# A change to a kernel

A Trainium2 kernel in raw Bass. Each change is traced through the code before it is run; then its result is given, and at the end why.

## The inputs

From the reference program:

~~~python
kernel_name = 'mk_decoder_postln_d1_seqx_r4_95dfd9'
~~~

The reference program's inputs, by name, type and shape:

~~~text
x: float32 [16, 256, 512]
ctx_2048: float32 [16, 256, 512]
L0_attn_Wq: float32 [512, 512]
L0_attn_Wk: float32 [512, 512]
L0_attn_Wv: float32 [512, 512]
L0_attn_Wo: float32 [512, 512]
L0_attn_bo: float32 [512]
L0_attn_lq1: float32 [16]
L0_attn_lq2: float32 [16]
L0_attn_lk1: float32 [16]
L0_attn_lk2: float32 [16]
L0_xattn_decay: float32 [1, 16, 1]
L0_ffn_W_fc: float32 [2048, 512]
L0_ffn_W_proj: float32 [512, 2048]
~~~

## The kernel

This version passes the check below. Parts that the changes do not touch are left out, as marked.

~~~python
import itertools
from contextlib import ExitStack
import concourse.bass as bass
from concourse import mybir
import numpy as np
F32 = mybir.dt.float32
F32R = mybir.dt.float32r
BF16 = mybir.dt.bfloat16
I32 = mybir.dt.int32
ALU = mybir.AluOpType
ACT = mybir.ActivationFunctionType
AX = mybir.AxisListType.X
P = 128
B, S, D = 16, 256, 512
T = B * S
SB = 512
NSB = T // SB
TT = SB // P
KC = D // P
H = 16
HD = D // H
QD = HD // 2
LANES = P // H
G = SB // LANES
HID = 2048
HC = HID // P
WGROUP = 64
FMAX = float(np.finfo(np.float32).max)
FEPS = float(np.finfo(np.float32).eps)
LN_EPS = 1e-5
LAM_INIT = 0.8 - 0.6 * float(np.exp(-0.3 * 12))
QSCALE = float(QD) ** -0.5
SCAN_SCALE = 2.0 ** -20
SCAN_CLAMP = 2.0 ** 59
SCAN_VAR_MAX = FMAX / D * SCAN_SCALE ** 2
RSQRT_MAGIC = 1597463007.0
def at(i, per, k):
    return i * per + k
def lane_slot(t):
    return (t % 4) * 2 + t // 4
def later(i):
    return not (isinstance(i, int) and i == 0)
# ... lines 43 to 49 stand in the diff
    wo_scr = nc.dram_tensor("wo_scr", [2, P, KC, D], F32, kind="Internal").ap()
    d_scr = nc.dram_tensor("d_scr", [P, 4, G // 4 * H], F32, kind="Internal").ap()
    w1_scr = nc.dram_tensor("w1_scr", [NSB, P, 2 * D], F32, kind="Internal").ap()
    w2_scr = nc.dram_tensor("w2_scr", [NSB, P, 2 * D], F32, kind="Internal").ap()
    with ExitStack() as stack:
# ... lines 55 to 62 stand in the diff
                spot[r] = region[r]
        def sb(r, name, shape, dt):
            size = int(np.prod(shape[1:])) * (2 if dt == BF16 else 4)
            where = spot[r]
            spot[r] += (size + 31) // 32 * 32
            return nc.alloc_sbuf_tensor_at(name, shape, dt, offset=where)
        ident = sb("s", "ident", [P, P], F32)
        ones = sb("s", "ones", [P, 1], F32)
        lvec = sb("s", "lvec", [P, 4, QD], F32)
        lprod = sb("s", "lprod", [P, 2, QD], F32)
        lsum = sb("s", "lsum", [P, 2], F32)
        lexp = sb("s", "lexp", [P, 2], F32)
        lam = sb("s", "lam", [P, 1], F32)
        row_max = sb("s", "row_max", [P, 2, G // 2], F32)
        row_sum = sb("s", "row_sum", [P, 2, G // 2], F32)
        row_inv = sb("s", "row_inv", [P, 2, G // 2], F32)
        o_ms = sb("s", "o_ms", [P, G], F32)
        o_rs = sb("s", "o_rs", [P, G], F32)
        blk = sb("s", "blk", [P, P], BF16)
        spot_s = spot["s"]
        gscale = sb("s", "gscale", [P, 2 * D], BF16)
        spot["s"] = spot_s
        late_sq = sb("s", "late_sq", [P, SB], F32)
        neg_half = sb("s", "neg_half", [P, TT], F32)
        three_halves = sb("s", "three_halves", [P, G], F32)
        pt1 = sb("s", "pt1", [P, G], F32)
        pt2 = sb("s", "pt2", [P, G], F32)
        stats = sb("s", "stats", [P, TT, 6], F32)
        o_stats = sb("s", "o_stats", [P, TT, 6], F32)
        moments = sb("s", "moments", [P, TT, 2], F32)
        ln_x = sb("s", "ln_x", [P, TT], F32)
        ln_rs = sb("s", "ln_rs", [P, TT], F32)
        h_ms = sb("s", "h_ms", [P, TT], F32)
        h_rs = sb("s", "h_rs", [P, TT], F32)
        dec = sb("s", "dec", [P, KC], F32)
        wh = sb("x", "wh", [P, 3, KC, D], F32R)
        wl = sb("x", "wl", [P, 3, KC, D], F32R)
        xth = sb("x", "xth", [P, 2, KC, SB], F32R)
        spot_x = spot["x"]
# ... lines 102 to 119 stand in the diff
        spot["c"] += G * H * 4
        wo_lo = sb("c", "wo_lo", [P, KC, D], F32R)
        spot["c"] -= KC * D * 4
        wo_raw = sb("c", "wo_raw", [P, KC, D], F32)
        wo_hi = sb("c", "wo_hi", [P, KC, D], F32R)
        restart()
        woh = sb("x", "woh", [P, KC, D], F32R)
        wol = sb("x", "wol", [P, KC, D], F32R)
        spot_x = spot["x"]
        ot = sb("x", "ot", [P, KC, SB], F32)
        spot["x"] = spot_x
        otl = sb("x", "otl", [P, KC, SB], F32R)
        oth = sb("x", "oth", [P, KC, SB], F32R)
        late = sb("x", "late", [P, 4, G // 2, 2 * H], F32)
        spot["x"] -= 4 * G * H * 4
        dbd_q = sb("x", "dbd_q", [P, LANES, G // 4, H], F32)
        spot_x = spot["x"]
        late_dt = sb("x", "late_dt", [P, G, H], F32)
        spot["x"] = spot_x
        vo = sb("x", "vo", [P, HD, G], F32)
        xb = sb("x", "xb", [P, TT, D], F32)
        x2n = sb("x", "x2n", [P, TT, D], F32)
        cx = sb("x", "cx", [P, KC, SB], F32)
        x2h = sb("x", "x2h", [P, KC, SB], F32R)
        bob = sb("x", "bob", [P, D], F32)
# ... lines 145 to 151 stand in the diff
        h_sq = sb("c", "h_sq", [P, 2, SB], F32)
        h_acc = sb("c", "h_acc", [P, SB], F32)
        x2c = sb("c", "x2c", [P, TT, D], F32)
        res = sb("c", "res", [P, TT, D], F32)
        spot["c"] -= G * H * 4
        late_neg = sb("c", "late_neg", [P, G // 2, 2 * H], F32)
        ps_f = stack.enter_context(nc.psum_tensor("ps_f", [P, 2, 512], F32))
        ps_s = stack.enter_context(nc.psum_tensor("ps_s", [P, 4, 512], F32))
        ps_o = stack.enter_context(nc.psum_tensor("ps_o", [P, 512], F32))
        ps_t = stack.enter_context(nc.psum_tensor("ps_t", [P, 512], F32))
        id_set = sem("id_set")
        const_ok = sem("const_ok")
        lam_ld, lam_step, lam_exp = sem("lam_ld"), sem("lam_step"), sem("lam_exp")
        wraw_ld = [sem(f"wraw_ld{m}") for m in range(4)]
        wtr_hi, wtr_lo, wo_wr = (sem(n) for n in ("wtr_hi", "wtr_lo", "wo_wr"))
        zeroed = sem("zeroed")
        passed = sem("passed")
        xa_ld = sem("xa_ld")
        wq_part = [sem(f"wq_part{k}") for k in range(KC - 1)]
# ... lines 171 to 177 stand in the diff
        d_wr, dbd_q_ld = sem("d_wr"), sem("dbd_q_ld")
        s_ps = sem("s_ps")
        s_neg, s_y, s_add, s_max, s_cap = (sem(n) for n in ("s_neg", "s_y", "s_add", "s_max", "s_cap"))
        s_sub, s_exp, s_sum = sem("s_sub"), sem("s_exp"), sem("s_sum")
        s_inv, s_p1, s_p2, s_diff = sem("s_inv"), sem("s_p1"), sem("s_p2"), sem("s_diff")
        av_ps = sem("av_ps")
        av_cp, av_sq = sem("av_cp"), sem("av_sq")
        o_red = sem("o_red")
        o_seed, o_root = sem("o_seed"), sem("o_root")
        n_root, m_root, m2_root = sem("n_root"), sem("m_root"), sem("m2_root")
        o_done = sem("o_done")
        o_rdy = sem("o_rdy")
        wt_ld = sem("wt_ld")
        wt_b, wt_sg = sem("wt_b"), sem("wt_sg")
        wt_ps = sem("wt_ps")
        wt_gs, wt_pn = sem("wt_gs"), sem("wt_pn")
        wt_md, wt_qs = sem("wt_md"), sem("wt_qs")
        wt_wr = sem("wt_wr")
        wo_ld, bo_ld, dec_ld = (sem(n) for n in ("wo_ld", "bo_ld", "dec_ld"))
        w1_ld = [sem(f"w1_ld{n}") for n in range(2)]
        w2_ld = [sem(f"w2_ld{n}") for n in range(2)]
        ot_ld, xb_ld, cx_ld = sem("ot_ld"), sem("xb_ld"), sem("cx_ld")
        ot_hi, ot_lo = sem("ot_hi"), sem("ot_lo")
        xb_bias = sem("xb_bias")
        cx_sq = sem("cx_sq")
        scanned = sem("scanned")
        rs_ps = sem("rs_ps")
        op_ps = sem("op_ps")
        y_done, y_st = sem("y_done"), sem("y_st")
        n_step = sem("n_step")
        x1_done = sem("x1_done")
        z_done, z_cap, z_st = sem("z_done"), sem("z_cap"), sem("z_st")
        x2_done = sem("x2_done")
# ... lines 211 to 235 left out
        LATE = NSB - 1
        def is_late(i):
            return isinstance(i, int) and i == LATE
        def mix_bank(i, c):
            return ps_t[:] if is_late(i) else ps_o[:]
        def o_tile(i):
            return vo if is_late(i) else o_sb
        def o_squares(i):
            return late_sq if is_late(i) else o_sq
# ... lines 245 to 248 left out
        def half(r):
            return slice(r * D, (r + 1) * D)
        def proj_bank(i, t):
            return ps_o[:] if later(i) else (ps_f[:, 0, :], ps_f[:, 1, :], ps_t[:], ps_o[:])[t]
# ... lines 253 to 260 left out
                body(h * 2, 0, True, True)
                body(h * 2 + 1, 1, True, True)
            body(NSB - 2, 0, True, True)
            body(NSB - 1, 1, True, True)
        LAG = 3
        AT_CTX = [0, 1, 2, 3]
        AT_PROJ = [2, 3, 4, 5]
        AT_SCAN = [7, 8, 9, 10]
        AT_OUT = 9
        LATE_CLEAN = {1: 1, 6: 2, 9: 3}
        LATE_SHIFT = {0: 0, 4: 1, 11: 2}
        LATE_EXP = {(0, 1): 0, (0, 5): 1, (0, 13): 2, (1, 0): 3}
        LATE_SECOND = {1: (0,), 2: (1, 3)}
        LATE_MIX = {(2, 11): 0, (3, 1): 1, (3, 4): 2, (4, 1): 3}
        LATE_ORDER = (0, 2, 1, 3)
        def phase_b(eng, body):
            body(0, True, False, True)
            for i in range(1, NSB - 2):
                body(i, True, True, True)
            body(NSB - 2, True, True, False)
            body(NSB - 1, False, True, False)
        block = stack.enter_context(nc.Block())
        @block.sync
        def _(sp):
            def wo_write():
                sp.wait_ge(wtr_hi, 16)
                sp.wait_ge(wtr_lo, 16)
                for part in range(2):
                    sp.dma_start(wo_scr[part], (wo_hi, wo_lo)[part][:].bitcast(F32)).then_inc(wo_wr, 16)
            def hold(*waits):
                for n, (signal, value) in enumerate(waits):
                    if n and not isinstance(value, int):
                        sp.sem_inc(passed, 1)
# ... lines 294 to 322 stand in the diff
                for t in lanes:
                    sp.dma_start(dbd[H * t:H * (t + 1), t, :, :],
                                 dt[H * t:H * (t + 1), :, :]).then_inc(dbd_ld, 16)
            def o_write(i):
                hold((o_done, at(i, 4, 4)))
                sp.dma_start(o_scr[i].rearrange("t (a e) g -> (t a) e g", e=HD), o_tile(i)[:]).then_inc(o_wr, 16)
            def late_spill():
                sp.wait_ge(d_tr, LATE + 1)
# ... lines 331 to 337 stand in the diff
                                 v_scr[LATE, t].rearrange("(h e) g -> h e g", e=HD)).then_inc(v2_ld, 16)
            def dbd_q_load(c):
                if c == 0:
                    sp.wait_ge(zeroed, 3)
                else:
                    sp.wait_ge(av_ps, at(LATE, 16, 4 * c))
                for t in range(LANES):
                    sp.dma_start(dbd_q[H * t:H * (t + 1), t, :, :].rearrange("p g h -> p (g h)"),
                                 d_scr[H * t:H * (t + 1), c, :]).then_inc(dbd_q_ld, 16)
            def x_load(i, par):
                hold((f_ps, at(i - 1, 12, 0)) if later(i - 1) else (xa_ld, 16))
                sp.dma_start(x_raw[:, par, :, :], xt_in[i]).then_inc(xa_ld, 16)
            def cx_load(i):
                sp.dma_start(cx[:], ctx_in[i]).then_inc(cx_ld, 16)
            def w_load(i, u):
                if u:
                    hold((wt_wr, at(i, 32, 16)))
                    sp.dma_start(w_in[:].rearrange("p (r d) -> p r d", d=D), proj_in[i]).then_inc(wt_ld, 16)
                    return
                if later(i):
                    hold((wt_wr, at(i, 32, 0)))
                sp.dma_start(w_in[:].rearrange("p (k n) -> p k n", k=KC), fc_in[i]).then_inc(wt_ld, 16)
            def w_write(i, u):
                hold((wt_qs, at(i, 4, 2 * u + 2)))
                sp.dma_start((w1_scr, w2_scr)[u][i], w_in[:]).then_inc(wt_wr, 16)
            def qkvo_load(m):
                sp.dma_start(weight_raw(m), w_qkvo[m]).then_inc(wraw_ld[m], 16)
            for k in range(KC):
                sp.dma_start(w_raw[:, 0, k, :], w_qkvo[0, :, k, :]).then_inc((*wq_part, wraw_ld[0])[k], 16)
                sp.dma_start(x_raw[:, 0, k, :], xt_in[0, :, k, :]).then_inc((*x_part, xa_ld)[k], 16)
            qkvo_load(1)
            w_load(0, 0)
# ... lines 370 to 372 left out
            for n, l in enumerate((lq1, lk1, lq2, lk2)):
                sp.dma_start(lvec[:, n, :], l.rearrange("(a n) -> a n", a=1).to_broadcast([P, QD])).then_inc(lam_ld, 16)
# ... lines 375 to 378 left out
            def body(i, par, do_2, do_1):
                if isinstance(i, int) and i == NSB - 1:
                    hold((f_ps, at(i, 12, 0)))
                    cx_load(0)
                    sp.dma_start(xb[:], x_t[0]).then_inc(xb_ld, 16)
                elif later(i):
                    x_load(i + 1, 1 - par)
                if do_2:
                    dbd_load(i - 2)
                if later(i):
                    w_write(i - 1, 1)
                    w_load(i, 0)
                if do_1:
                    second_half_load(i - 1)
                if do_1:
                    v2_load(i - 1)
                w_write(i, 0)
                w_load(i, 1)
                first_half_load(i)
                if not later(i):
                    wo_write()
                if do_2:
                    o_write(i - 2)
            phase_a(sp, body)
            def ot_load(i):
                for c in range(KC):
                    sp.dma_start(ot[:, c, :].rearrange("p (t g) -> p t g", g=G),
                                 o_scr[i, :, c * P:(c + 1) * P, :].rearrange("t p g -> p t g")).then_inc(ot_ld, 16)
            def w1_load(n):
                part = slice(n * NSB // 2, (n + 1) * NSB // 2)
                sp.dma_start(w1[:, part, :, :].rearrange("p i k n -> p i (k n)").bitcast(F32),
                             w1_scr[part].rearrange("i p n -> p i n")).then_inc(w1_ld[n], 16)
            def w2_load(n):
                part = slice(n * NSB // 2, (n + 1) * NSB // 2)
                sp.dma_start(w2[:, n * HC // 2:(n + 1) * HC // 2, :].rearrange("p (i r) d -> p i (r d)", r=2).bitcast(F32),
                             w2_scr[part].rearrange("i p n -> p i n")).then_inc(w2_ld[n], 16)
            dbd_load(NSB - 2, range(0, LANES, 2))
            hold((f_ps, at(NSB, 12, 0)), (wo_wr, 32), (o_wr, 16))
# ... lines 417 to 423 stand in the diff
            hold((av_ps, at(NSB - 1, 16, 0)), (wt_wr, at(NSB, 32, 0)))
            w2_load(0)
            hold((op_ps, TT))
            ot_load(1)
            hold((s_ps, at(NSB, 16, 0)))
            w1_load(0)
            w1_load(1)
            w2_load(1)
            hold((rs_ps, TT))
            cx_load(1)
            hold((x2_done, TT))
            sp.dma_start(xb[:], x_t[1]).then_inc(xb_ld, 16)
            o_write(NSB - 2)
            def body_b(i, prep, fin):
                if i == 2:
                    late_spill()
                    dbd_q_load(0)
                if i == 3:
                    dbd_q_load(2)
                    dbd_q_load(3)
                if prep:
                    hold((op_ps, at(i, TT, 2 * TT)), (o_wr, at(i, 16, 48)))
                    ot_load(i + 2)
                if fin:
                    hold((o2_done, at(i, TT, 0)))
                    sp.dma_start(out_t[i - 1], res[:]).then_inc(out_wr, 16)
                if prep:
                    hold((rs_ps, at(i, TT, 2 * TT)))
                    cx_load(i + 2)
                    hold((x2_done, at(i, TT, 2 * TT)))
                    sp.dma_start(xb[:], x_t[i + 2]).then_inc(xb_ld, 16)
                if i == 2:
                    dbd_q_load(1)
                if i == 4:
                    o_write(LATE)
# ... lines 459 to 462 left out
            body_b(NSB - 1, False, True)
            for t in (0, 2):
                hold((o2_done, at(NSB - 1, TT, t + 2)))
                sp.dma_start(out_t[NSB - 1][:, t:t + 2, :], res[:, t:t + 2, :]).then_inc(out_wr, 16)
            sp.wait_ge(out_wr, 16 * (NSB + 1))
        @block.tensor
        def _(pe):
            pe.wait_ge(id_set, 2)
            def project(i, n, par):
                if n >= 2 or later(i):
                    pe.wait_ge(f_ev, at(i, 12, n - 1))
                if n == 0 and later(i):
                    pe.wait_ge(xt_lo, at(i, KC, KC))
                cols = slice((n % 4) * P, (n % 4 + 1) * P)
                for k in range(KC):
                    if n % 4 == 0 and not later(i):
                        pe.wait_ge(wtr_lo, n + k + 1)
                    for w, xx in ((wh, xth), (wh, xtl), (wl, xth)):
                        last = nc.tensor.matmul(ps_f[:, n % 2, :], w[:, n // 4, k, cols], xx[:, par, k, :],
                                                start=(k == 0 and xx is xth and w is wh),
                                                stop=(k == KC - 1 and w is wl))
                last.then_inc(f_ps, 1)
            def scores(i, c, first, end):
                if first == 0:
                    if c % 2 == 0:
                        pe.wait_ge(qbd_ld, at(i, 256, 128 * (c // 2 + 1)))
                    if c == 0:
                        pe.wait_ge(k2_ld, at(i, 16, 16))
                    if c >= 2 or later(i):
                        pe.wait_ge(s_y, at(i, 4, c - 1))
                for n in range(first, end):
                    gq, j = n // 4, n % 4
# ... lines 495 to 501 stand in the diff
            def mix(i, c, first, end):
                if first == 0:
                    if c == 0:
                        pe.wait_ge(dbd_ld, at(i, 128, 128))
                        pe.wait_ge(v2_ld, at(i, 128, 128))
                        pe.wait_ge(wt_gs, at(i + 1, 4, 4))
                    if c >= 1 or later(i):
                        pe.wait_ge(av_cp, at(i, 4, c))
                for n in range(first, end):
                    gq, jj = n // 4, n % 4
                    b8, b7 = jj // 2, jj % 2
                    last = nc.tensor.matmul(mix_bank(i, c)[32 * jj:32 * (jj + 1), gq * P:(gq + 1) * P],
                                            v2[:, :, jj * 16 + 4 * c + gq],
                                            dbd[:, :, (4 * c + gq) * 4 + b7 * 2 + b8, :],
                                            start=True, stop=True)
                    if gq == 3:
                        last.then_inc(av_ps, 1)
            def late_mix(i, c):
                pe.wait_ge(dbd_q_ld, 128 * (c + 1))
                if c == 0:
                    pe.wait_ge(v2_ld, at(LATE, 128, 128))
                if c == 0:
                    pe.wait_ge(z_done, at(i + 1, TT, TT - 1))
                elif c == 2:
                    pe.wait_ge(av_cp, at(LATE, 4, 2))
                else:
                    pe.wait_ge(m_step, i)
                for n in range(G // 4):
                    gq, jj = n // 4, n % 4
                    b8, b7 = jj // 2, jj % 2
                    last = nc.tensor.matmul(mix_bank(LATE, c)[32 * jj:32 * (jj + 1), gq * P:(gq + 1) * P],
                                            vo[:, :, jj * 16 + 4 * c + gq],
# ... lines 534 to 537 left out
            def w_sums(i, u, r):
# ... lines 539 to 542 left out
                elif u or r or later(i):
# ... lines 544 to 547 left out
            def project_first():
                for k in range(KC):
                    pe.wait_ge(wtr_lo, k + 1)
                    pe.wait_ge(xt_lo, k + 1)
                    for n in range(2):
                        for w, xx in ((wh, xth), (wh, xtl), (wl, xth)):
                            last = nc.tensor.matmul(ps_f[:, n, :], w[:, 0, k, n * P:(n + 1) * P], xx[:, 0, k, :],
# ... lines 555 to 558 left out
            def body(i, par, do_2, do_1):
                for n in range(12):
                    if later(i) or n >= 2:
                        project(i, n, par)
                    elif n == 0:
# ... lines 564 to 572 left out
            def out_project(i, t, beside=None):
                if t == 0:
# ... lines 575 to 578 left out
                    if not later(i):
                        pe.wait_ge(wo_ld, 32)
                        pe.wait_ge(f_ev, at(NSB, 12, 0))
                elif later(i):
                    pe.wait_ge(y_done, at(i, TT, t))
                elif t == 2:
                    pe.wait_ge(wt_gs, 4 * NSB)
                elif t == 3:
                    pe.wait_ge(av_cp, 4 * (NSB - 1))
                rows = slice(t * P, (t + 1) * P)
                for k in range(KC):
                    for a, w in ((oth, woh), (oth, wol), (otl, woh)):
                        last = nc.tensor.matmul(proj_bank(i, t), a[:, k, rows], w[:, k, :],
# ... lines 592 to 597 left out
            def scan_transpose(i, t):
# ... lines 599 to 603 left out
                elif t == 1:
# ... lines 605 to 623 left out
            def up(i, j):
# ... lines 625 to 631 left out
                for k in range(KC):
                    for xx in (x2h, x2l):
                        last = nc.tensor.matmul(ps_f[:, j % 2, :], w1[:, j // 2, k, (j % 2) * P:(j % 2 + 1) * P], xx[:, k, :],
                                                start=(k == 0 and xx is x2h), stop=(k == KC - 1 and xx is x2l))
                last.then_inc(f1_ps, 1)
            def down(i, j):
# ... lines 638 to 641 left out
                elif j == 0:
# ... lines 643 to 688 left out
            def body_b(i, prep, fin, ahead):
                for j in range(HC):
# ... lines 691 to 693 left out
                    if prep and j == HC - 2:
                        if i == 2:
                            pe.wait_ge(av_cp, at(LATE, 4, 1))
# ... lines 697 to 702 left out
                    if prep:
                        if j in AT_PROJ:
                            out_project(i + 1, AT_PROJ.index(j))
                        if j in AT_SCAN:
                            if i in (3, 4) and j == AT_SCAN[0]:
                                pe.wait_ge(av_cp, at(LATE, 4, i))
                            scan_transpose(i + 1, AT_SCAN.index(j))
                if not prep:
                    down_last()
                    return
                for j in range(HC - LAG, HC):
                    if j < HC - 1:
                        x2_transpose(i + 1, j - HC + LAG + 2)
                    down(i, j)
            phase_b(pe, body_b)
        @block.scalar
        def _(act):
            def w_upper(m, k):
                if m == 0:
                    act.wait_ge((*wq_part, wraw_ld[0])[k], 16)
                elif k == 0:
                    act.wait_ge(wraw_ld[m], 16)
                nc.scalar.activation(weight_part(m, k, wh, 0), weight_raw(m)[:, k, :], ACT.Copy,
                                     scale=QSCALE if m == 0 else 1.0).then_inc(wtr_hi, 1)
            def x_upper(i, par, k):
                if not later(i):
                    act.wait_ge((*x_part, xa_ld)[k], 16)
                elif k == 0:
                    act.wait_ge(xa_ld, at(i, 16, 16))
                nc.scalar.activation(xth[:, par, k, :], x_raw[:, par, k, :], ACT.Copy).then_inc(xt_hi, 1)
            for k in range(KC):
                w_upper(0, k)
                x_upper(0, 0, k)
            for k in range(KC):
# ... lines 737 to 757 stand in the diff
                nc.scalar.activation(y, y, ACT.Exp).then_inc(s_exp, 1)
            def mixed(i, c):
                act.wait_ge(av_cp, at(i, 4, c + 1))
                if c >= 1:
                    act.wait_ge(o_red, at(i, 4, c))
                nc.scalar.activation(o_squares(i)[:].rearrange("p (j g e) -> p j g e", j=4, e=HD),
                                     o_chunk(i, c).rearrange("p e j g -> p j g e"), ACT.Square).then_inc(av_sq, 1)
            def w_abs(i, u):
                act.wait_ge(wt_ld, at(i, 32, 16 * (u + 1)))
                if u or later(i):
                    act.wait_ge(wt_qs, at(i, 4, 2 * u))
                nc.scalar.activation(w_b[:], w_in[:], ACT.Abs).then_inc(wt_b, 1)
            def w_sign(i, u):
                act.wait_ge(wt_b, at(i, 2, u + 1))
                nc.scalar.activation(w_in[:], w_in[:], ACT.Sign).then_inc(wt_sg, 1)
            def body(i, par, do_2, do_1):
                for n in range(12):
                    f_copy(i, n)
                    if not later(i) and n < 8:
                        w_upper(2 + n // 4, n % 4)
                    if do_1 and n in (1, 3, 8, 11):
                        exps(i - 1, (1, 3, 8, 11).index(n))
                    if n == 2:
                        w_abs(i, 0)
                        w_sign(i, 0)
                    if do_2 and n in (4, 5, 6):
                        mixed(i - 2, n - 4)
                    if do_2 and n == 6:
                        mixed(i - 2, 3)
                    if n == 7 and not (isinstance(i, int) and i == NSB - 1):
                        for k in range(KC):
                            x_upper(i + 1, 1 - par, k)
                    if n == 9:
                        w_abs(i, 1)
                    if n == 10:
                        w_sign(i, 1)
                if not later(i):
                    act.wait_ge(lam_step, 2)
                    nc.scalar.activation(lexp[:], lsum[:], ACT.Exp).then_inc(lam_exp, 1)
            phase_a(act, body)
            def out_upper(i):
                act.wait_ge(ot_ld, at(i, 64, 64))
                if later(i):
                    act.wait_ge(op_ps, at(i, TT, 0))
                nc.scalar.activation(oth[:], ot[:], ACT.Copy).then_inc(ot_hi, 1)
            def ctx_square(i, k):
                if k == 0:
                    act.wait_ge(cx_ld, at(i, 16, 16))
                    if later(i):
                        act.wait_ge(rs_ps, at(i, TT, 0))
                nc.scalar.activation(cx[:, k, :], cx[:, k, :], ACT.Square).then_inc(cx_sq, 1)
# ... lines 809 to 816 stand in the diff
                nc.scalar.activation(x2h[:, :, t * P:(t + 1) * P],
                                     x2_bank(i, t).rearrange("p (k t) -> p k t", k=KC),
                                     ACT.Copy).then_inc(xx_hi, 1)
            def hidden(i, j):
                act.wait_ge(f1_ps, at(i, HC, j + 1))
                if j >= 1 or later(i):
                    act.wait_ge(h_done, at(i, HC, j))
                nc.scalar.activation(r_sb[:], ps_f[:, j % 2, :], ACT.Relu).then_inc(r_done, 1)
                act.wait_ge(r_done, at(i, HC, j + 1))
                if j >= 4 or later(i):
                    act.wait_ge(hh_done, at(i, HC, j - 3))
                    act.wait_ge(hl_done, at(i, HC, j - 3))
                    act.wait_ge(hq_done, at(i, HC, j - 3))
                nc.scalar.activation(h_sb[:, j % 4, :], r_sb[:], ACT.Square).then_inc(h_done, 1)
                act.wait_ge(h_done, at(i, HC, j + 1))
                if j >= 4 or later(i):
                    act.wait_ge(f2_ps, at(i, HC, j - 3))
                nc.scalar.activation(hh[:, j % 4, :], h_sb[:, j % 4, :], ACT.Copy).then_inc(hh_done, 1)
            def hidden_square(i, j):
                if j >= 2:
                    act.wait_ge(ha_done, at(i, HC - 1, max(j - 2, 1)))
                elif later(i):
                    act.wait_ge(ha_done, at(i, HC - 1, j - 1))
                nc.scalar.activation(h_sq[:, j % 2, :], h_sb[:, j % 4, :], ACT.Square).then_inc(hq_done, 1)
            act.wait_ge(d_tr, NSB - 1)
            for t in range(1, LANES, 2):
                act.dma_start(dbd[H * t:H * (t + 1), t, :, :],
                              dt[H * t:H * (t + 1), :, :]).then_inc(dbd_ld, 16)
            mixed(NSB - 2, 0)
            mixed(NSB - 2, 1)
            out_upper(0)
            mixed(NSB - 2, 2)
# ... lines 849 to 854 left out
            def body_b(i, prep, fin, ahead):
                for j in range(HC):
# ... lines 857 to 871 left out
                    if (i, j) in LATE_EXP:
                        exps(LATE, LATE_EXP[i, j])
                    if (i, j - 1) in LATE_MIX:
                        mixed(LATE, LATE_MIX[i, j - 1])
                    if j == (6 if later(i) else 9):
# ... lines 877 to 881 left out
                        nc.scalar.activation(x2c[:], x2n[:], ACT.Copy).then_inc(x2_cp, 1)
# ... lines 883 to 888 left out
                for t in range(TT):
                    if not prep:
                        act.wait_ge(f2_tile, t + 1)
                    nc.scalar.activation(res[:, t, :], ps_s[:, t, :], ACT.Copy).then_inc(f2_ev, 1)
            phase_b(act, body_b)
        @block.vector
        def _(v):
# ... lines 896 to 922 left out
            def soft_first(i, c):
                y = sc[:, c % 2, :, :]
                mx = row_max[:, c % 2, :]
                v.wait_ge(s_ps, at(i, 16, 4 * (c + 1)))
# ... lines 927 to 967 left out
            def late_turn(c):
                v.wait_ge(s_ps, at(LATE, 16, 4 * (c + 1)))
# ... lines 970 to 972 left out
            def late_clean(c):
                y = late[:, c, :, :]
                if c == 0:
                    v.wait_ge(s_y, at(LATE, 4, 4))
                    v.wait_ge(wt_qs, 4 * NSB)
                nc.vector.tensor_scalar(late_neg[:], y, 0.0, -FMAX, ALU.min, ALU.max).then_inc(s_neg, 1)
                v.wait_ge(s_neg, at(LATE, 4, c + 1))
                nc.vector.scalar_tensor_tensor(out=y, in0=y, scalar=0.0, in1=late_neg[:], op0=ALU.max,
                                               op1=ALU.add).then_inc(s_add, 1)
            def late_shift(c):
                y = late[:, c, :, :]
                mx = row_max[:, c % 2, :]
                v.wait_ge(s_add, at(LATE, 4, c + 1))
                nc.vector.tensor_reduce(out=mx, in_=y, op=ALU.max, axis=AX).then_inc(s_max, 1)
                v.wait_ge(s_max, at(LATE, 4, c + 1))
                nc.vector.tensor_scalar(mx, mx, FMAX, None, ALU.min).then_inc(s_cap, 1)
                v.wait_ge(s_cap, at(LATE, 4, c + 1))
# ... lines 990 to 992 left out
            def late_second(c):
                n, s, gh = LATE_ORDER.index(c), c // 2, c % 2
                inv = row_inv[:, c % 2, :]
                v.wait_ge(s_exp, at(LATE, 4, c + 1))
                nc.vector.tensor_reduce(out=row_sum[:, c % 2, :], in_=late[:, c, :, :], op=ALU.add,
                                        axis=AX).then_inc(s_sum, 1)
                v.wait_ge(s_sum, at(LATE, 4, n + 1))
                nc.vector.reciprocal(inv, row_sum[:, c % 2, :]).then_inc(s_inv, 1)
                v.wait_ge(s_inv, at(LATE, 4, n + 1))
# ... lines 1002 to 1009 left out
                v.wait_ge(s_p1, at(LATE, 2, gh + 1))
                v.wait_ge(s_p2, at(LATE, 2, gh + 1))
                first = late[:, gh, :, 0:H]
                nc.vector.tensor_tensor(first, first, kept, ALU.subtract).then_inc(s_diff, 1)
            def late_diff_turn():
                v.wait_ge(s_diff, at(LATE, 2, 2))
# ... lines 1016 to 1033 left out
            def square_sum(i, c):
                v.wait_ge(av_sq, at(i, 4, c + 1))
                nc.vector.tensor_reduce(out=o_ms[:].rearrange("p (j g) -> p j g", j=4)[:, :, 4 * c:4 * (c + 1)],
                                        in_=o_squares(i)[:].rearrange("p (j g e) -> p j g e", j=4, e=HD), op=ALU.add,
                                        axis=AX).then_inc(o_red, 1)
            def rms_seed(i):
# ... lines 1040 to 1042 left out
                nc.vector.tensor_scalar(o_ms[:], o_ms[:], HALF_UNIT / HD, HALF_UNIT * LN_EPS, ALU.mult,
# ... lines 1044 to 1129 left out
            def scan(i, chunks):
                for k in chunks:
                    v.wait_ge(cx_sq, at(i, TT, k + 1))
                    for b in range(SB // S):
# ... lines 1134 to 1218 left out
            def body_b(i, prep, fin, ahead):
# ... lines 1220 to 1225 left out
                for j in range(HC):
# ... lines 1227 to 1262 left out
                    if (i, j) in LATE_MIX:
                        mixed_turn(LATE, LATE_MIX[i, j])
                    if (i, j - 2) in LATE_MIX:
                        square_sum(LATE, LATE_MIX[i, j - 2])
                    if (i, j) == (4, 4):
                        rms_seed(LATE)
# ... lines 1269 to 1295 left out
        def _(pool):
            nc.gpsimd.memset(ident[:], 0.0).then_inc(id_set, 1)
            pool.wait_ge(id_set, 1)
            nc.gpsimd.affine_select(out=ident[:], in_=ident[:], compare_op=ALU.not_equal, fill=1.0, base=0,
# ... lines 1300 to 1309 left out
            nc.gpsimd.memset(qbd[:], 0.0).then_inc(zeroed, 1)
            nc.gpsimd.memset(dbd[:], 0.0).then_inc(zeroed, 1)
            def o_scale(i, *windows):
# ... lines 1313 to 1325 left out
                for part in range(4):
                    if windows:
                        pool.wait_ge(*windows[part])
                    rows = slice(HD // 4 * part, HD // 4 * (part + 1))
                    nc.gpsimd.tensor_tensor(o_tile(i)[:, rows, :], o_tile(i)[:, rows, :],
                                            o_rs[:].unsqueeze(1).to_broadcast([P, HD // 4, G]), ALU.mult).then_inc(o_done, 1)
# ... lines 1332 to 1353 left out
            def late_clear():
                pool.wait_ge(d_tr, LATE + 1)
# ... lines 1356 to 1366 left out
            def out_root(i):
                root(m2_step, at(i, 2, 2), ln_x, ln_rs, m2_root)
            pool.wait_ge(bo_ld, 16)
            for t in range(TT):
                add_bias(0, t)
            x1_root(0)
            x2_root(0)
            o_scale(NSB - 2)
            def body_b(i, prep, fin, ahead):
                if prep:
                    if fin:
                        pool.wait_ge(f2_ps, at(i, HC, -1))
                    for t in range(TT):
                        add_bias(i + 1, t)
                if fin:
                    hidden_root(i - 1)
                if i == 2:
                    late_clear()
                if fin:
                    out_root(i - 1)
                if prep:
                    x1_root(i + 1)
                if i == 4:
                    o_scale(LATE)
                if prep:
                    x2_root(i + 1)
            phase_b(pool, body_b)
            hidden_root(NSB - 1)
            for r in range(2):
                pair = slice(2 * r, 2 * r + 2)
                pool.wait_ge(m2_step, at(NSB - 1, 2, 2 * r + 2))
                nc.gpsimd.tensor_tensor(ln_rs[:, pair], ln_x[:, pair], neg_half[:, pair], ALU.pow).then_inc(m2_root, 1)
# ... lines 1399 to 1408 stand in the diff
    arrays["ctx_turned"] = turned(inputs["ctx_2048"])
    arrays["qkvo"] = qkvo.reshape(4, KC, P, D).transpose(0, 2, 1, 3)
    arrays["fc_turned"] = inputs["L0_ffn_W_fc"].reshape(NSB, 2 * P, KC, P).transpose(0, 3, 2, 1)
    arrays["proj_turned"] = inputs["L0_ffn_W_proj"].reshape(D, NSB, 2, P).transpose(1, 3, 2, 0)
    return {name: np.ascontiguousarray(a) for name, a in arrays.items()}
def kernel(**inputs):
    import concourse.bacc as bacc
    from concourse.bass_utils import run_bass_kernel_spmd
    nc = bacc.Bacc("TRN2", target_bir_lowering=False, num_devices=1)
    arrays = {f"in_{name}": a for name, a in layouts({n: np.asarray(a) for n, a in inputs.items()}).items()}
    ap = {name[3:]: nc.dram_tensor(name, a.shape, mybir.dt.from_np(a.dtype), kind="ExternalInput").ap()
          for name, a in arrays.items()}
    out = nc.dram_tensor("out_y", (B, S, D), F32, kind="ExternalOutput").ap()
    program(nc, ap["x"], ap["x_turned"], ap["ctx_turned"], ap["qkvo"], *(ap[n] for n in INPUTS[1:]),
            ap["fc_turned"], ap["proj_turned"], out)
    result = run_bass_kernel_spmd(nc, [arrays], core_ids=[0])
    return result.results[0]["out_y"]
~~~

## The check

Each version is built for the chip and then run in the instruction-level simulator with its race detector on. The run must end, and the outputs must be finite and agree with the reference within bounds. A version can fail by a data race, a semaphore race, a deadlock, NaN or inf, wrong values, a read of memory that it has not written, or a refusal by the build. The simulator fills memory that was never written with NaN and refuses most reads of bytes that still belong to an earlier tile. The race detector takes semaphore waits and drains, with what follows from them, as order. Queue order serves between TensorE's matmuls and transposes, except in the row-tile case below; on another engine it does not order a compute instruction's write after an earlier compute instruction's read, whatever the distance. It also counts as data races, when nothing orders them, two engines on one PSUM bank and 32-partition quadrant, reads included; two matmuls from different row tiles of one tiling mode into one bank and quadrant; and two Pool instructions in which different Q7 cores both read or both write the same 16 partitions, the cores being counted from each operand's start partition. A wait on an engine's compute instruction covers its earlier compute instructions. Most reads of SBUF or PSUM bytes last written under another tensor's name are refused, padding included.

## Change 1, to the kernel above

~~~diff
--- before.py
+++ after.py
@@ -43,7 +43,7 @@
 def program(nc, x_in, xt_in, ctx_in, w_qkvo, bo, lq1, lq2, lk1, lk2, decay, fc_in, proj_in, out):
     x_t = x_in.rearrange("b s d -> (b s) d").rearrange("(i t p) d -> i p t d", i=NSB, p=P)
     out_t = out.rearrange("b s d -> (b s) d").rearrange("(i t p) d -> i p t d", i=NSB, p=P)
-    q_scr = nc.dram_tensor("q_scr", [NSB, D, SB], F32, kind="Internal").ap()
+    q_scr = nc.dram_tensor("q_scr", [NSB, 2, P, LANES, 2 * G], F32, kind="Internal").ap()
     k_scr = nc.dram_tensor("k_scr", [NSB, LANES, D, G], F32, kind="Internal").ap()
     v_scr = nc.dram_tensor("v_scr", [NSB, LANES, D, G], F32, kind="Internal").ap()
     o_scr = nc.dram_tensor("o_scr", [NSB, LANES, D, G], F32, kind="Internal").ap()
@@ -55,8 +55,8 @@
         def sem(name):
             return stack.enter_context(nc.semaphore(name))
         base = (nc.sbuf_base + 31) // 32 * 32
-        region = {"x": base, "y": base + 90 * 1024, "z": base + 122 * 1024,
-                  "c": base + 154 * 1024, "s": base + 202 * 1024}
+        region = {"x": base, "y": base + 92 * 1024, "z": base + 124 * 1024,
+                  "c": base + 156 * 1024, "s": base + 202 * 1024}
         spot = dict(region)
         def restart():
             for r in "xyzc":
@@ -102,18 +102,23 @@
         x_raw = sb("x", "x_raw", [P, 2, KC, SB], F32)
         spot["x"] = spot_x
         xtl = sb("x", "xtl", [P, 2, KC, SB], F32R)
-        f_sb = sb("x", "f_sb", [P, 3, SB], F32)
+        spot_x = spot["x"]
+        q_sb = sb("x", "q_sb", [P, 2, SB, 2], F32)
+        spot["x"] = spot_x
+        f_sb = sb("x", "f_sb", [P, 4, SB], F32)
         w_in = sb("x", "w_in", [P, 2 * D], F32)
-        qbd = sb("y", "qbd", [P, LANES, H, G], F32)
+        qbd = sb("y", "qbd", [P, LANES, H // 2, G, 2], F32)
         dbd = sb("z", "dbd", [P, LANES, G, H], F32)
         k2 = sb("c", "k2", [P, 2 * H, G], F32)
         v2 = sb("c", "v2", [P, HD, G], F32)
         sc = sb("c", "sc", [P, 2, G // 2, 2 * H], F32)
         st = sb("c", "st", [P, G // 2, 2 * H], F32)
         p1 = sb("c", "p1", [P, G, H], F32)
+        spot_c = spot["c"]
+        o_sq = sb("c", "o_sq", [P, SB], F32)
+        spot["c"] = spot_c
         dt = sb("c", "dt", [P, G, H], F32)
         o_sb = sb("c", "o_sb", [P, HD, G], F32)
-        o_sq = sb("c", "o_sq", [P, SB], F32)
         w_b = sb("c", "w_b", [P, 2 * D], BF16)
         restart()
         w_raw = sb("c", "w_raw", [P, 3, KC, D], F32)
@@ -145,7 +150,7 @@
         x2l = sb("x", "x2l", [P, KC, SB], F32R)
         w1 = sb("y", "w1", [P, NSB, KC, 2 * P], F32R)
         w2 = sb("z", "w2", [P, HC, D], F32R)
-        r_sb = sb("c", "r_sb", [P, SB], F32)
+        r_sb = sb("x", "r_sb", [P, SB], F32)
         h_sb = sb("c", "h_sb", [P, 4, SB], F32)
         hh = sb("c", "hh", [P, 4, SB], F32R)
         hl = sb("c", "hl", [P, 4, SB], F32R)
@@ -171,7 +176,7 @@
         x_part = [sem(f"x_part{k}") for k in range(KC - 1)]
         xt_hi, xt_lo = sem("xt_hi"), sem("xt_lo")
         f_ps, f_ev = sem("f_ps"), sem("f_ev")
-        f_wr = [sem(f"f_wr{n}") for n in range(3)]
+        f_wr = [sem(f"f_wr{n}") for n in range(4)]
         qbd_ld = sem("qbd_ld")
         k2_ld, v2_ld, dbd_ld = sem("k2_ld"), sem("v2_ld"), sem("dbd_ld")
         d_tr, o_wr = sem("d_tr"), sem("o_wr")
@@ -294,29 +299,32 @@
                     sp.wait_ge(signal, value)
                 if not isinstance(waits[-1][1], int):
                     sp.sem_inc(passed, 1)
-            def f_written(i, chunks):
-                return [(f_wr[n % 3], at(i, 64, 16 * (n // 3 + 1))) for n in chunks]
+            def q_written(i, s):
+                return [(f_wr[2 * s], at(i, 48, 16))]
+            def k_written(i):
+                return [(f_wr[n], at(i, 48 - 16 * (n % 2), 32 - 16 * (n % 2))) for n in range(4)]
+            def v_written(i):
+                return [(f_wr[n], at(i, 48 - 16 * (n % 2), 48 - 16 * (n % 2))) for n in range(4)]
             def q_load(i, s):
                 for t in range(LANES):
-                    sp.dma_start(qbd[H * t:H * (t + 1), lane_slot(t), :, :],
-                                 q_scr[i, s * 256:(s + 1) * 256, t * G:(t + 1) * G]
-                                 .rearrange("(d a) g -> d a g", a=H)).then_inc(qbd_ld, 16)
+                    sp.dma_start(qbd[H * t:H * (t + 1), lane_slot(t), :, :, :].rearrange("p a g r -> p a (g r)"),
+                                 q_scr[i, s, :, t, :].rearrange("(d a) n -> d a n", a=H // 2)).then_inc(qbd_ld, 16)
             def k2_load(i):
                 sp.dma_start(k2[:], k_scr[i].rearrange("t (d h) g -> (t d) h g", h=2 * H)).then_inc(k2_ld, 16)
             def v2_load(i):
                 hold(*([(av_ps, at(i, 16, 0))] if later(i) else []),
-                     *f_written(i, (9, 10, 11)))
+                     *v_written(i))
                 for t in range(LANES):
                     at_t = H * (2 * (t % 4) + t // 4)
                     sp.dma_start(v2[at_t:at_t + H, :, :],
                                  v_scr[i, t].rearrange("(h e) g -> h e g", e=HD)).then_inc(v2_ld, 16)
             def first_half_load(i):
                 hold(*([(s_ps, at(i, 16, 0))] if later(i) else [(zeroed, 2)]),
-                     *f_written(i, (0, 1, 5, 6, 7)))
+                     *q_written(i, 0), *k_written(i))
                 k2_load(i)
                 q_load(i, 0)
             def second_half_load(i):
-                hold((s_ps, at(i, 16, 8)), *f_written(i, (2, 3)))
+                hold((s_ps, at(i, 16, 8)), *q_written(i, 1))
                 q_load(i, 1)
             def dbd_load(i, lanes=range(LANES)):
                 hold((d_tr, i + 1))
@@ -331,7 +339,7 @@
                 sp.dma_start(d_scr[:].rearrange("p c n -> p (c n)"),
                              late_dt[:].rearrange("p g h -> p (g h)")).then_inc(d_wr, 16)
                 sp.wait_ge(d_wr, 16)
-                hold(*f_written(LATE, (9, 10, 11)))
+                hold(*v_written(LATE))
                 for t in range(LANES):
                     at_t = H * (2 * (t % 4) + t // 4)
                     sp.dma_start(vo[at_t:at_t + H, :, :],
@@ -417,7 +425,7 @@
             ot_load(0)
             sp.dma_start(woh[:].bitcast(F32), wo_scr[0]).then_inc(wo_ld, 16)
             sp.dma_start(wol[:].bitcast(F32), wo_scr[1]).then_inc(wo_ld, 16)
-            hold((f_wr[0], at(NSB, 64, 0)))
+            hold((f_wr[0], at(NSB, 48, 0)))
             sp.dma_start(bob[:], bo.rearrange("(a n) -> a n", a=1).to_broadcast([P, D])).then_inc(bo_ld, 16)
             second_half_load(NSB - 1)
             w_write(NSB - 1, 1)
@@ -495,7 +503,7 @@
                     g = j * 16 + (c % 2) * 8 + gq
                     last = nc.tensor.matmul(ps_s[32 * j:32 * (j + 1), 2 * (c % 2) + gq // 4,
                                                  (gq % 4) * P:(gq % 4 + 1) * P],
-                                            k2[:, :, g], qbd[:, :, :, g].rearrange("p a b -> p (a b)"),
+                                            k2[:, :, g], qbd[:, :, :, g, :].rearrange("p l a r -> p (l a) r"),
                                             start=True, stop=True)
                     if gq == 7:
                         last.then_inc(s_ps, 1)
@@ -737,21 +745,31 @@
                 w_upper(1, k)
             def f_copy(i, n):
                 act.wait_ge(f_ps, at(i, 12, n + 1))
-                if n >= 3 or later(i):
-                    act.wait_ge(f_wr[n % 3], at(i, 64, 16 * (n // 3)))
+                if n < 4 and n % 2 == 0 and later(i):
+                    act.wait_ge(f_wr[n], at(i, 48, 0))
+                    act.wait_ge(f_wr[n + 1], at(i, 32, 0))
+                if 4 <= n < 8 and n % 2 == 0:
+                    act.wait_ge(f_wr[n % 4], at(i, 48, 16))
+                if n >= 8:
+                    act.wait_ge(f_wr[n % 4], at(i, 48 - 16 * (n % 2), 32 - 16 * (n % 2)))
                 rows = slice((n % 4) * P, (n % 4 + 1) * P)
-                if n < 8:
-                    nc.scalar.activation(f_sb[:, n % 3, :], ps_f[:, n % 2, :], ACT.Copy).then_inc(f_ev, 1)
+                if n < 4:
+                    nc.scalar.activation(q_sb[:, n // 2, :, n % 2], ps_f[:, n % 2, :], ACT.Copy).then_inc(f_ev, 1)
+                elif n < 8:
+                    nc.scalar.activation(f_sb[:, n % 4, :], ps_f[:, n % 2, :], ACT.Copy).then_inc(f_ev, 1)
                 else:
-                    nc.scalar.activation(f_sb[:, n % 3, :].rearrange("p (l m g) -> p l m g", l=LANES, m=4),
+                    nc.scalar.activation(f_sb[:, n % 4, :].rearrange("p (l m g) -> p l m g", l=LANES, m=4),
                                          ps_f[:, n % 2, :].rearrange("p (m l g) -> p l m g", l=LANES, m=4),
                                          ACT.Copy).then_inc(f_ev, 1)
+                if n in (0, 2):
+                    return
                 act.wait_ge(f_ev, at(i, 12, n + 1))
                 if n < 4:
-                    act.dma_start(q_scr[i, rows, :], f_sb[:, n % 3, :]).then_inc(f_wr[n % 3], 16)
+                    act.dma_start(q_scr[i, n // 2].rearrange("p t n -> p (t n)"),
+                                  q_sb[:, n // 2, :, :].rearrange("p n r -> p (n r)")).then_inc(f_wr[n - 1], 16)
                 else:
                     act.dma_start((k_scr, v_scr)[n // 8][i, :, rows, :].rearrange("t f g -> f t g"),
-                                  f_sb[:, n % 3, :].rearrange("p (t g) -> p t g", g=G)).then_inc(f_wr[n % 3], 16)
+                                  f_sb[:, n % 4, :].rearrange("p (t g) -> p t g", g=G)).then_inc(f_wr[n % 4], 16)
             def exps(i, c):
                 act.wait_ge(s_sub, at(i, 4, c + 1))
                 y = late[:, c, :, :] if is_late(i) else sc[:, c % 2, :, :]
@@ -809,8 +827,8 @@
             def x2_upper(i, t):
                 act.wait_ge(xx_ps, at(i, TT, t + 1))
                 if t == 0 and not later(i):
-                    for n in range(3):
-                        act.wait_ge(f_wr[n], at(NSB, 64, 0))
+                    for n in range(4):
+                        act.wait_ge(f_wr[n], at(NSB, 48 - 16 * (n % 2), 0))
                     act.wait_ge(wt_wr, at(NSB, 32, 0))
                 if t == 0 and later(i):
                     act.wait_ge(f1_ps, at(i, HC, 0))
@@ -1399,10 +1417,12 @@
 INPUTS = ["x", "L0_attn_bo", "L0_attn_lq1", "L0_attn_lq2", "L0_attn_lk1", "L0_attn_lk2", "L0_xattn_decay"]
 def turned(a):
     return a.reshape(NSB, SB, KC, P).transpose(0, 3, 2, 1)
-def head_columns(w, order):
-    return w.T.reshape(D, H, QD, 2).transpose(0, *order).reshape(D, D)
+def q_columns(w):
+    return w.T.reshape(D, H // 2, 2, QD, 2).transpose(0, 4, 2, 3, 1).reshape(D, D)
+def k_columns(w):
+    return w.T.reshape(D, H, QD, 2).transpose(0, 2, 3, 1).reshape(D, D)
 def layouts(inputs):
-    qkvo = np.stack([head_columns(inputs["L0_attn_Wq"], (3, 2, 1)), head_columns(inputs["L0_attn_Wk"], (2, 3, 1)),
+    qkvo = np.stack([q_columns(inputs["L0_attn_Wq"]), k_columns(inputs["L0_attn_Wk"]),
                      inputs["L0_attn_Wv"].T, inputs["L0_attn_Wo"].T])
     arrays = {name: inputs[name] for name in INPUTS}
     arrays["x_turned"] = turned(inputs["x"])
~~~

### Trace

1. Hunks in order.
 - `q_scr` becomes [NSB, 2, P, LANES, 2G].
 - Regions y, z and c move up 2 KiB; s stays, so c shrinks to 46 KiB.
 - `q_sb` is laid over `f_sb`, which grows to 4 slots. `qbd` gains an inner pair dimension. `o_sq` moves onto `dt`, and `w_b` moves down.
 - `r_sb` moves from c to x.
 - `f_wr` gets 4 semaphores.
 - `q_written`, `k_written` and `v_written` replace `f_written`; the `q_load` pattern, the loads' holds and the `bob` hold follow.
 - The `scores` moving operand, the `f_copy` and `x2_upper` waits, and the host column order change.

2. Space, in bytes.
 - x, phase A: wh 24576 + wl 24576 + xth 16384 + xtl 16384 = 81920; f_sb 8192 and w_in 4096 give 94208 = 92 KiB, exactly the region. q_sb is 2·512·2·4 = 8192, the same as f_sb.
 - c, phase A (KiB): k2 0-8, v2 8-16, sc 16-24, st 24-28, p1 28-32, dt 32-36 with o_sq 32-34, o_sb 36-44, w_b 44-46. Exactly full.
 - y: qbd is 8·8·64·2·4 = 32768, as before.
 - x, phase B: bob 80-82, x2l 82-90, r_sb 90-92.
 - c, phase B: h_sb 0-8, hh 8-16, hl 16-24, h_sq 24-28, h_acc 28-30, x2c 30-38, res 38-46.
 Everything fits.

3. Does the q data keep its meaning? The host column is s·256 + r·128 + d·8 + a, with head = 2a + r. Chunk n = 2s + r lands on partition d·8 + a and is written to `q_sb[:, n // 2, :, n % 2]`. The DMA stores free index tok·2 + r = t·128 + 2g + r. `q_load` splits partitions as (d a) and puts row 16t + d at [slot, a, (g r)]. The matmul reads `"p l a r -> p (l a) r"`: strides l = 1024 and a = 128 merge (8·128), and columns run l, then head 2a + r, the old order. `k_columns` equals the old K order. The values agree.

4. `f_wr` counts per trip: [0] gets n = 1, 4, 8 = 48; [1] gets n = 5, 9 = 32; [2] gets n = 3, 6, 10 = 48; [3] gets n = 7, 11 = 32. `k_written` waits 48i+32 and 32i+16; `v_written` waits 48i+48 and 32i+32; `q_written` waits 48i+16. Can two writes in flight meet one wait? At n = 4 ACT waits for 48i+16 before its next increment of [0]; n = 8 waits 48i+32; n = 9 waits 32i+16; the next trip's n = 0 waits 48i and 32i with its own i. At i = 3: 144 and 96, both full totals. No two increments of one semaphore are outstanding, so this closes.

5. Aliasing of q_sb and f_sb. Half 0 is slots 0 and 1, half 1 is slots 2 and 3. n = 0 waits for the n = 8 and 9 stores, n = 2 for 10 and 11; n = 4 and 6 wait for the q stores, and n = 5 and 7 stand behind them on ACT. `if n in (0, 2): return` skips only the store; f_ev still rises, and n = 1 waits f_ev 12i+2 before storing the full half. Every byte is rewritten under the reading name.

6. o_sq on dt. `mixed(i-2, c)` waits `av_cp`, which follows `av_ps`, which PE issues after `dbd_ld` reaches 128(i-1); so the DMA has finished reading dt(i-2). dt(i-1) depends on the last `exps(i-1, 3)` at n = 11, after the n = 6 mixing. The turn itself is in lines left out, but the printed late form waits s_diff, and Vector's wait on its own later semaphore covers its earlier o_sq read. For NSB-2 the same 128 count covers both the SP and ACT lanes, and LATE uses late_dt and late_sq. No fault shown.

7. r_sb at x 90-92 lies on the second half of w_in (88-92). ACT writes r_sb in `hidden`, after `x2_upper(0, 0)`, which waits `wt_wr` 256. bob lies exactly on f_sb slot 0, and its hold is f_wr[0] 384. x2l covers slots 1 to 3; ACT waits all four counts before `xx_hi`. Closed.

8. `late_neg` is placed by `spot["c"] -= G * H * 4`, that is 4096 back from the end of res. Before, that was 44-48: the old o_sq and w_b. Now it is 42-46: w_b, and the last 2 KiB of o_sb. What still uses o_sb at 42-44? Rows are 256 bytes, so rows 24-31: part 3 of `o_scale(NSB - 2)` on Pool, read and written in place, then `o_write(NSB - 2)` on SP, which reads it all.

9. Is `late_clean(0)` ordered after those? It waits `(s_y, at(LATE, 4, 4))` and `(wt_qs, 4 * NSB)`, that is, the late score turns and the w_b users. Neither follows from o_done or o_wr. `LATE_SHIFT = {0: 0, ...}` needs chunk 0 clean by j = 0 of trip 0, and `LATE_CLEAN` has chunk 1 at j = 1. Pool runs `o_scale(NSB - 2)` after `x2_root(0)`, so the root signal that Vector needs for its first x2 does not cover it. SP issues `o_write(NSB - 2)` only after `x2_done` reaches TT and then o_done. That places the o_sb users around the start of trip 0, beside the late_neg writes.

10. Could another printed line close it? The printed hold on the o_wr store at this stage stands on SP, before `ot_load(i + 2)`; by itself that orders no `late_neg` write on Vector. ACT delays x2c to j = 9 in trip 0, after the first late cleans. The call site of `late_clean(0)` is left out; before the change, as far as the printed lines show, no Vector buffer in c touched o_sb in phase B (hl 18-26, late_neg 44-48), so none of the printed waits serves this overlap. Different engines order only by semaphores, as the Trainium skill's overview of independent engines says.

11. Other c shifts. h_sb covers k2 and hh covers v2, both last read by PE before `up(0, ·)`; x2c still meets o_sb at 36-38, as it did at 36-40. The `wo_hi` staging ends at 44, below w_b. These hold.

12. The layout, counts and q permutation hold. The fault expected is Vector writing late_neg over rows 24-31 of o_sb while Pool scales them or the o_scr store reads them, with no semaphore path between. It stands on every schedule as an unordered pair, ahead of any wrong values or a refused read of renamed bytes. A data race is forecast; the remaining doubt is the unprinted call site.

Verdict before the run: it fails with a data race (chance of passing: 10 in 100).

### Result

The version failed with a data race.

~~~text
RaceCondition: Single-core race (core 0)
WRITE(late_neg_124) without proper synchronization with prior op WRITE(o_sb_93) which is Pool instruction #197, but this WRITE is only synchronized with Pool instructions through #181.
Prior Instruction I-12623 :  PL TensorTensor out=[dt.float32@o_sb_93_set+1536:[[2048, 128], [1, 512]]] in=[dt.float32@o_sb_93_set+1536:[[2048, 128], [1, 512]], dt.float32@o_rs_60_set:[[64, 128], [0, 8], [1, 64]]] op=AluOpType.mult  update:S[o_done]++1
Current Instruction I-10253 : DVE TensorScalarPtr wait:S[wt_qs]>=32 out=[dt.float32@late_neg_124_set:[[1024, 128], [1, 1024]]] in=[dt.float32@late_104_set:[[4096, 128], [1, 1024]], 0, -340282346638528860000000000000000000000] op0=AluOpType.min reverse0=False op1=AluOpType.max reverse1=False apply_transpose=False is_tensor_scalar_addr=False is_scalar_tensor_tensor=False is_tensor_tensor_scan=False negate_second_output=False  update:S[s_neg]++1
~~~

## Trying a fix

Steps 8 and 9 hold: late_neg_124 at c 42-46 KiB meets rows 24-31 of o_sb_93 (36-44), the message's +1536 floats, scaled by Pool #197; at this write Vector is synchronized only through Pool #181. A repair can keep the early late_neg off o_sb, leaving x2c, already ordered, there.

~~~diff
--- before.py
+++ after.py
@@ -156,9 +156,10 @@
         hl = sb("c", "hl", [P, 4, SB], F32R)
         h_sq = sb("c", "h_sq", [P, 2, SB], F32)
+        spot_c = spot["c"]
+        late_neg = sb("c", "late_neg", [P, G // 2, 2 * H], F32)
+        spot["c"] = spot_c
+        res = sb("c", "res", [P, TT, D], F32)
+        x2c = sb("c", "x2c", [P, TT, D], F32)
         h_acc = sb("c", "h_acc", [P, SB], F32)
-        x2c = sb("c", "x2c", [P, TT, D], F32)
-        res = sb("c", "res", [P, TT, D], F32)
-        spot["c"] -= G * H * 4
-        late_neg = sb("c", "late_neg", [P, G // 2, 2 * H], F32)
         ps_f = stack.enter_context(nc.psum_tensor("ps_f", [P, 2, 512], F32))
         ps_s = stack.enter_context(nc.psum_tensor("ps_s", [P, 4, 512], F32))
~~~

In KiB, late_neg takes 28-32, exactly p1; res takes 28-36, x2c 36-44, h_acc 44-46, so c stays at 46. The late s_y wait likely covers p1, and wt_qs covers w_b under h_acc. x2c met o_sb before, so its write likely follows the whole store, and res follows on ACT. The risk is an unprinted early use of h_acc or p1, or a second fault hidden by the first. Chance of passing: 80 in 100.

The patched version passed the check.

The patch cures the fault: `late_neg` at 28–32 KiB no longer meets `o_sb`, without an added wait and with every line of the change kept. Four phase-B buffers changed places. That `x2c` was "already ordered" is a guess at left-out lines, since the waits in front of its printed write in `body_b` are not shown; the run bears it out at 36–44. The patched version was not run on a chip. No further place to mend shows in the printed lines.

## Why change 1 failed

The rule, from the message and the stated check: two engines writing the same bytes need an order made by semaphore waits or drains, directly or through what follows from them. Before the change `late_neg` lay at 44–48 KiB, clear of `o_sb`, so placement protected these lines and no wait had to.

The result on a chip could be wrong: the Trainium skill's architecture overview calls unsynchronised access by independent engines a real hazard, and either side's data could be lost. Not run.

The trace in hindsight. The forecast was right, by the right cause. Steps 8 and 9 decided it. Step 9's placing of the cleaning at j = 0 and step 10's "no Vector buffer in c touched o_sb in phase B" rest on left-out lines; `res` did overlap `o_sb` at 40–44 before, and whether Vector works on it is not printed. Step 6's order of the `dt` turns was likewise partly unseen. The result settles the doubt over the unprinted call site. In the failing version the o_scr store against `late_neg` is likely a second unordered pair, which no run reported; the patched version no longer has that overlap.

To carry over. When a region shrinks or a buffer in it is moved, recompute the bytes of each later buffer in it, overlays placed by a relative step back included, and check that its first write is ordered after the last use of whatever it now covers.
